# A change to a kernel

A Trainium2 kernel in raw Bass. Each change is traced through the code before it is run; then its result is given, and at the end why.

## The inputs

From the reference program:

~~~python
kernel_name = 'mk_xattn_ffn_d1_seqx_r8_60aa10'
~~~

The reference program's inputs, by name, type and shape:

~~~text
x: float32 [32, 64, 256]
ctx_2048: float32 [32, 64, 256]
mask_BxS2_ik0: int32 [32, 64]
L0_xattn_Wq: float32 [256, 256]
L0_xattn_bq: float32 [256]
L0_xattn_Wk: float32 [256, 256]
L0_xattn_bk: float32 [256]
L0_xattn_Wv: float32 [256, 256]
L0_xattn_bv: float32 [256]
L0_xattn_Wo: float32 [256, 256]
L0_xattn_bo: float32 [256]
L0_xattn_ln_gamma: float32 [256]
L0_xattn_ln_beta: float32 [256]
L0_xattn_residual_scale: float32 []
L0_ffn_gate_w: float32 [8, 256]
L0_ffn_wd: float32 [8, 64, 256]
L0_ffn_bd: float32 [8, 64]
L0_ffn_wu: float32 [8, 256, 64]
L0_ffn_bu: float32 [8, 256]
L0_ffn_ws_d: float32 [64, 256]
L0_ffn_bs_d: float32 [64]
L0_ffn_ws_u: float32 [256, 64]
L0_ffn_bs_u: float32 [256]
~~~

## The kernel

This version passes the check below. Parts that the changes do not touch are left out, as marked.

~~~python
import numpy as np
import concourse.bass as bass
from concourse import mybir
from contextlib import ExitStack
B, S, H = 32, 64, 256
NH, HD = 16, 16
NE, BOT = 8, 64
TOK = B * S
P = 128
KT = H // P
CH = 256
NCH = TOK // CH
TPC = CH // P
BPC = CH // S
PAIRS = NH // 2
PPH = PAIRS // KT
PM = NE * BOT // P
SG = BOT + NE
LN_EPS = 1e-5
SUM_EPS = 1e-8
SCORE_SCALE = 1.0 / float(np.sqrt(HD))
# ... lines 22 to 29 stand in the diff
    ACT = mybir.ActivationFunctionType
    es = ExitStack()
    with es:
        def sb(name, shape, dt=f32):
            return es.enter_context(nc.sbuf_tensor(name, shape, dt))
        def sem(name):
# ... lines 36 to 42 stand in the diff
        wsg_sb = sb("wsg_sb", [P, KT, SG])
# ... lines 44 to 49 stand in the diff
        iota = sb("iota", [P, NE])
        mask_i = sb("mask_i", [P, B], mybir.dt.int32)
        mask_f = sb("mask_f", [P, B])
        e_cap = sb("e_cap", [P, B])
        rs_in, rs, rs2 = sb("rs_in", [P, 1]), sb("rs", [P, 1]), sb("rs2", [P, 1])
        x_sb = sb("x_sb", [P, NCH * TPC * H])
        y_sb = sb("y_sb", [P, NCH * TPC * H])
        ctx_sb = sb("ctx_sb", [P, KT, CH])
        st1, mv1 = sb("st1", [P, TPC, 6]), sb("mv1", [P, TPC, 2])
        ve1, rstd1 = sb("ve1", [P, TPC]), sb("rstd1", [P, TPC])
        nm1, nmr1 = sb("nm1", [P, TPC]), sb("nmr1", [P, TPC])
# ... lines 61 to 78 stand in the diff
        g_sb, gc_sb = sb("g_sb", [P, PM, CH]), sb("gc_sb", [P, PM, CH])
        hs_sb = sb("hs_sb", [P, CH])
        lg_sb = sb("lg_sb", [SG, CH])
        lt_sb, m8 = sb("lt_sb", [P, TPC, NE]), sb("m8", [P, TPC, NE])
        i8 = sb("i8", [P, TPC, NE], mybir.dt.uint32)
        eq0, eq1 = sb("eq0", [P, TPC, NE]), sb("eq1", [P, TPC, NE])
# ... lines 85 to 88 left out
        banks = [es.enter_context(nc.psum_tensor(f"bank{n}", [P, 512], f32)) for n in range(8)]
        b_t, b_q, b_k, b_s, b_pv, b_den, b_o = (banks[0], banks[1], banks[2], banks[3:5], banks[5],
                                                banks[6], banks[7])
        b_t2, b_sg, b_gt, b_d, b_bc, b_u = banks[0], banks[1], banks[2], banks[3:5], banks[5:7], banks[7]
        x0_in, x1_in, xr_in = sem("x0_in"), sem("x1_in"), sem("xr_in")
        ident_in, wq_in, wk_in, wv_in, vec_in = (sem("ident_in"), sem("wq_in"), sem("wk_in"),
                                                 sem("wv_in"), sem("vec_in"))
        mask_in, attn_w_in, ffn_w_in, iota_in = (sem("mask_in"), sem("attn_w_in"), sem("ffn_w_in"),
                                                 sem("iota_in"))
        ctx_in, qbd_in, stored = sem("ctx_in"), sem("qbd_in"), sem("stored")
        zeros_set, pool_const, ones_set, hs_ones, cap_set, rs_set = (
            sem("zeros_set"), sem("pool_const"), sem("ones_set"), sem("hs_ones"), sem("cap_set"),
# ... lines 101 to 107 stand in the diff
        s_psum, e_ready, p_ready = sem("s_psum"), sem("e_ready"), sem("p_ready")
        den_psum, rden_ready, ctxn_ready, o_psum = (sem("den_psum"), sem("rden_ready"),
                                                    sem("ctxn_ready"), sem("o_psum"))
        t_ready, statso_raw, statso = sem("t_ready"), sem("statso_raw"), sem("statso")
        p_veo, p_pwo, xb_ready, coef_o = sem("p_veo"), sem("p_pwo"), sem("xb_ready"), sem("coef_o")
        u_ready, y_ready, stats2_raw, stats2 = (sem("u_ready"), sem("y_ready"), sem("stats2_raw"),
                                                sem("stats2"))
        p_ve2, p_pw2, coef2 = sem("p_ve2"), sem("p_pw2"), sem("coef2")
        h2_ready, t2_psum, h2t_ready = sem("h2_ready"), sem("t2_psum"), sem("h2t_ready")
        sg_psum, lg_ready, lt_psum, lt_ready = (sem("sg_psum"), sem("lg_ready"), sem("lt_psum"),
                                                sem("lt_ready"))
        m8_ready, i8_ready, dl_ready, e2_ready, eq_ready = (sem("m8_ready"), sem("i8_ready"),
                                                            sem("dl_ready"), sem("e2_ready"),
                                                            sem("eq_ready"))
        s12_ready, r1_ready, r2_ready, w_ready, comb_ready = (sem("s12_ready"), sem("r1_ready"),
                                                              sem("r2_ready"), sem("w_ready"),
                                                              sem("comb_ready"))
        ct_psum, ct_ready, hs_ready = sem("ct_psum"), sem("ct_ready"), sem("hs_ready")
        d_psum, bc_psum, g_ready, gc_ready = sem("d_psum"), sem("bc_psum"), sem("g_ready"), sem("gc_ready")
        u_psum, out_ready = sem("u_psum"), sem("out_ready")
        def tile(buf, c, t):
            return buf[:, bass.ds((c * TPC + t) * H, H)]
        def chunk(buf, c):
            return buf[:, bass.ds(c * TPC * H, TPC * H)]
        def held(engine, value):
            return value if isinstance(value, int) else engine.snap(engine.to_reg(value))
        def wait_alone(engine, signal, value, passed):
            engine.wait_ge(passed, 1)
            engine.wait_ge(signal, value)
        block = es.enter_context(nc.Block())
        @block.sync
        def _(sp):
            def load_ctx(c):
                src = ctx_t[0] if isinstance(c, int) and c == 0 else ctx_t[bass.ds(c, 1)]
# ... lines 142 to 153 stand in the diff
            nc.sync.dma_start(xs[:, 0:TPC], xv[:, 0:TPC]).then_inc(x0_in, 16)
            nc.sync.dma_start(ident[:, :], ident_d[:, 0:P]).then_inc(ident_in, 16)
# ... lines 156 to 173 stand in the diff
                                  chunk(y_sb, j).rearrange("p (t d) -> p t d", d=H)).then_inc(stored, 16)
            sp.wait_ge(stored, 16 * NCH)
        @block.tensor
        def _(pe):
            def matmul(o, w, m, first=True, last=True):
                return nc.tensor.matmul(o, w, m, start=first, stop=last)
            def transpose_h(c):
                pe.wait_ge(h_ready, c + 1)
                for k in range(KT):
                    for t in range(TPC):
                        o = k * CH + t * P
                        done = nc.tensor.transpose(b_t[:, o:o + P], h_sb[:, t, k * P:(k + 1) * P],
                                                   ident[:, :])
                done.then_inc(t_psum, 1)
            def project(dst, w, m_sb, done_sem):
                for m in range(KT):
                    for k in range(KT):
                        done = matmul(dst[:, m * CH:(m + 1) * CH], w[:, k, m * P:(m + 1) * P],
                                      m_sb[:, k, :], k == 0, k == KT - 1)
                done.then_inc(done_sem, 1)
            def values(c):
                for b in range(BPC):
                    for k in range(KT):
                        for par in range(2):
                            done = matmul(b_t[S * par:S * par + S, b * P:(b + 1) * P],
# ... lines 199 to 210 stand in the diff
                for hf in range(KT):
                    for j in range(PPH):
                        matmul(b_pv[32 * j:32 * j + 32, (hf * BPC + b) * S:(hf * BPC + b + 1) * S],
                               vbd[:, b, hf * PPH + j, :, :], p_sb[:, b, hf, j, :])
            def denominators(c):
                for j in range(PPH):
                    for hf in range(KT):
                        done = matmul(b_den[32 * j:32 * j + 32, hf * CH:(hf + 1) * CH], ones_bd[:, :],
                                      p_sb[:, :, hf, j, :])
                done.then_inc(den_psum, 1)
            def project_out(c):
                pe.wait_ge(ctxn_ready, c + 1)
                for t in range(TPC):
                    for k in range(KT):
                        done = matmul(b_o[:, t * H:(t + 1) * H], ctxn[:, k, t * P:(t + 1) * P],
                                      wo_sb[:, k, :], k == 0, k == KT - 1)
                done.then_inc(o_psum, 1)
            def queries(c):
                pe.wait_ge(ht_ready, c + 1)
                project(b_q, wq_sb, ht_sb, q_psum)
            def keys_values(c):
# ... lines 232 to 258 stand in the diff
                    for t in range(TPC):
                        o = k * CH + t * P
                        done = nc.tensor.transpose(b_t2[:, o:o + P], h2_sb[:, t, k * P:(k + 1) * P],
                                                   ident[:, :])
                done.then_inc(t2_psum, 1)
            def shared_and_gates(c):
                pe.wait_ge(h2t_ready, c + 1)
                for k in range(KT):
                    done = matmul(b_sg[0:SG, 0:CH], wsg_sb[:, k, :], h2t_sb[:, k, :], k == 0, k == KT - 1)
                done.then_inc(sg_psum, 1)
            def logits_to_tokens(c):
                wait_alone(pe, lg_ready, c + 1, t_psum)
                for t in range(TPC):
                    done = nc.tensor.transpose(b_gt[:, CH + t * NE:CH + (t + 1) * NE],
# ... lines 273 to 279 left out
            def down(c, half):
                for q in range(2):
                    m = 2 * half + q
                    for k in range(KT):
                        done = matmul(b_d[half][:, q * CH:(q + 1) * CH], wdn_sb[:, k, m * P:(m + 1) * P],
                                      h2t_sb[:, k, :], k == 0, k == KT - 1)
                done.then_inc(d_psum, 1)
            def broadcast_combine(c):
                pe.wait_ge(ct_ready, c + 1)
                for half in range(2):
                    for q in range(2):
                        done = matmul(b_bc[half][:, q * CH:(q + 1) * CH], sel_sb[BOT:SG, 2 * half + q, :],
                                      hs_sb[BOT:SG, :])
                    done.then_inc(bc_psum, 1)
            def up(c, t):
                tok = slice(t * P, (t + 1) * P)
                matmul(b_u[:, t * H:(t + 1) * H], hs_sb[0:SG + 1, tok], w5_sb[:, :], True, False)
                for m in range(PM):
                    if t == 0 and m % 2 == 0:
                        pe.wait_ge(gc_ready, 2 * c + m // 2 + 1)
                    done = matmul(b_u[:, t * H:(t + 1) * H], gc_sb[:, m, tok], wup_sb[:, m, :],
                                  False, m == PM - 1)
                return done
            def mix(c, prev, nxt):
                down(c, 0)
                combine_to_rows(c)
                if nxt:
                    transpose_h2(c + 1)
                down(c, 1)
                broadcast_combine(c)
                pe.wait_ge(hs_ready, c + 1)
                if nxt:
                    shared_and_gates(c + 1)
                if prev:
                    pe.wait_ge(out_ready, c)
                up(c, 0)
                if nxt:
                    logits_to_tokens(c + 1)
                up(c, 1).then_inc(u_psum, 1)
            pe.wait_ge(ident_in, 16)
            transpose_h(0)
            pe.wait_ge(wq_in, 16)
            queries(0)
            pe.wait_ge(wk_in, 16)
# ... lines 324 to 340 stand in the diff
            mix(NCH - 1, True, False)
        @block.scalar
        def _(act):
            def normalise(c):
                act.wait_ge(coef1, c + 1)
                for t in range(TPC):
                    done = nc.scalar.activation(h_sb[:, t, :], tile(x_sb, c, t), ACT.Identity,
                                                bias=nmr1[:, t:t + 1], scale=rstd1[:, t:t + 1])
                done.then_inc(h_ready, 1)
            def take_ht(c):
# ... lines 351 to 381 stand in the diff
                    done = nc.scalar.activation(h2_sb[:, t, :], tile(y_sb, c, t), ACT.Identity,
                                                bias=nmr2[:, bass.ds(c * TPC + t, 1)],
                                                scale=rstd2[:, bass.ds(c * TPC + t, 1)])
                done.then_inc(h2_ready, 1)
            def take_h2t(c):
                act.wait_ge(t2_psum, c + 1)
                nc.scalar.activation(h2t_sb[:, :, :].rearrange("p k t -> p (k t)"), b_t2[:, :],
                                     ACT.Copy).then_inc(h2t_ready, 1)
            def gelu_shared(c):
                act.wait_ge(sg_psum, c + 1)
                nc.scalar.activation(hs_sb[0:BOT, :], b_sg[0:BOT, 0:CH], ACT.Gelu,
                                     bias=vec_sb[0:BOT, C_BS:C_BS + 1]).then_inc(hs_ready, 1)
            def gelu(c, half):
                act.wait_ge(d_psum, 2 * c + half + 1)
                for q in range(2):
                    m = 2 * half + q
                    done = nc.scalar.activation(g_sb[:, m, :], b_d[half][:, q * CH:(q + 1) * CH], ACT.Gelu,
                                                bias=vec_sb[:, C_BD + m:C_BD + m + 1])
                done.then_inc(g_ready, 1)
            def mix(c, nxt):
                if nxt:
                    normalise2(c + 1)
                gelu(c, 0)
                gelu(c, 1)
                if nxt:
                    take_h2t(c + 1)
                    act.wait_ge(u_psum, c + 1)
                    gelu_shared(c + 1)
# ... lines 410 to 417 stand in the diff
            nc.scalar.dma_start(wo_sb[:, :, :], wo).then_inc(attn_w_in, 16)
            nc.scalar.dma_start(bo_sb[:, :], bo.partition_broadcast(P)).then_inc(attn_w_in, 16)
            nc.scalar.dma_start(gamma_sb[:, :], gamma.partition_broadcast(P)).then_inc(attn_w_in, 16)
            nc.scalar.dma_start(beta_sb[:, :], beta.partition_broadcast(P)).then_inc(attn_w_in, 16)
# ... lines 422 to 434 stand in the diff
            mix(NCH - 1, False)
        @block.vector
        def _(dve):
            V = nc.vector
            def stats_x(c, n):
                for t in range(TPC):
                    done = V.bn_stats(st1[:, t, :], tile(x_sb, c, t))
                done.then_inc(stats1_raw, 1)
                wait_alone(dve, stats1_raw, n, stats1_raw)
                for t in range(TPC):
                    done = V.bn_aggr(mv1[:, t, :], st1[:, t, :])
                done.then_inc(stats1, 1)
            def cap(c, b):
                dve.wait_ge(e_ready, BPC * c + b + 1)
# ... lines 449 to 464 stand in the diff
                dve.wait_ge(rden_ready, c + 1)
                V.tensor_tensor(ctxn[:, :, :].rearrange("p k t -> p (k t)"), b_pv[:, :], rden[:, :],
# ... lines 467 to 496 stand in the diff
                wait_alone(dve, stats2_raw, c + 1, stats1_raw)
                for t in range(TPC):
                    done = V.bn_aggr(mv2[:, t, :], st2[:, t, :])
                done.then_inc(stats2, 1)
            def attend(c, prev, nxt):
                if nxt:
                    stats_x(c + 1, held(dve, c + 2))
                cap(c, 0)
                cap(c, 1)
                if prev:
# ... lines 507 to 517 stand in the diff
            def choose(c):
                dve.wait_ge(lt_psum, c + 1)
                V.tensor_copy(lt_sb[:, :, :].rearrange("p t e -> p (t e)"),
                              b_gt[:, CH:CH + TPC * NE]).then_inc(lt_ready, 1)
                wait_alone(dve, lt_ready, c + 1, stats1_raw)
                for t in range(TPC):
                    done = V.max(m8[:, t, :], lt_sb[:, t, :])
                done.then_inc(m8_ready, 1)
                dve.wait_ge(m8_ready, c + 1)
                V.tensor_tensor(dl[:, :].unsqueeze(2), m8[:, :, 1:2], m8[:, :, 0:1],
                                ALU.subtract).then_inc(dl_ready, 1)
                for t in range(TPC):
                    done = V.max_index(i8[:, t, :], m8[:, t, :], lt_sb[:, t, :])
                done.then_inc(i8_ready, 1)
                dve.wait_ge(i8_ready, c + 1)
                for n, eq in enumerate((eq0, eq1)):
                    done = V.tensor_tensor(eq[:, :, :], iota[:, :].unsqueeze(1).broadcast_to([P, TPC, NE]),
                                           i8[:, :, n:n + 1].broadcast_to([P, TPC, NE]), ALU.is_equal)
                done.then_inc(eq_ready, 1)
            def combine(c):
                dve.wait_ge(e2_ready, c + 1)
                V.tensor_scalar(s12[:, :], e2[:, :], 1.0, None, ALU.add).then_inc(s12_ready, 1)
                dve.wait_ge(s12_ready, c + 1)
                V.reciprocal(r1[:, :], s12[:, :]).then_inc(r1_ready, 1)
                dve.wait_ge(r1_ready, c + 1)
                V.tensor_tensor(r2[:, :], e2[:, :], r1[:, :], ALU.mult).then_inc(r2_ready, 1)
                dve.wait_ge(r2_ready, c + 1)
                dve.wait_ge(eq_ready, c + 1)
                V.tensor_tensor(w0[:, :, :], eq0[:, :, :], r1[:, :].unsqueeze(2).broadcast_to([P, TPC, NE]),
                                ALU.mult)
                V.tensor_tensor(w1[:, :, :], eq1[:, :, :], r2[:, :].unsqueeze(2).broadcast_to([P, TPC, NE]),
# ... lines 549 to 555 stand in the diff
                    dve.wait_ge(bc_psum, 2 * c + half + 1)
                    dve.wait_ge(g_ready, 2 * c + half + 1)
                    V.tensor_tensor(gc_sb[:, 2 * half:2 * half + 2, :].rearrange("p m t -> p (m t)"),
                                    g_sb[:, 2 * half:2 * half + 2, :].rearrange("p m t -> p (m t)"),
                                    b_bc[half][:, :], ALU.mult).then_inc(gc_ready, 1)
# ... lines 561 to 574 stand in the diff
            for par in range(2):
# ... lines 576 to 582 stand in the diff
            V.tensor_scalar(mask_f[:, :], mask_f[:, :], 0.5, E_HI, ALU.is_gt, ALU.mult).then_inc(cap_set, 1)
            dve.wait_ge(rs_set, 1)
# ... lines 585 to 609 stand in the diff
            def coef_x(c, n):
                wait_alone(pool, stats1, n, pool_const)
                G.tensor_scalar(ve1[:, :].unsqueeze(2), mv1[:, :, 1:2], LN_EPS, 1.0, ALU.add,
                                ALU.mult).then_inc(p_ve1, 1)
                wait_alone(pool, p_ve1, n, pool_const)
                G.tensor_scalar(nm1[:, :].unsqueeze(2), mv1[:, :, 0:1], -1.0, 0.0, ALU.mult,
                                ALU.add).then_inc(p_nm1, 1)
                pool.wait_ge(p_nm1, c + 1)
# ... lines 618 to 642 stand in the diff
                G.tensor_tensor(rstd2[:, bass.ds(c * TPC, TPC)], ve2[:, :], neg_half[:, :],
                                ALU.pow).then_inc(p_pw2, 1)
# ... lines 645 to 661 stand in the diff
                pool.wait_ge(e2_ready, c + 1)
            for n, (dst, value) in enumerate(((neg_half, -0.5), (base_e, float(np.e)))):
                G.memset(dst[:, :], value).then_inc(pool_const, 1)
                pool.wait_ge(pool_const, n + 1)
            coef_x(0, 1)
            pool.wait_ge(coef1, 1)
            attend(0, False, True)
            pool.wait_ge(xr_in, 16)
            pool.wait_ge(attn_w_in, 16 * 4)
# ... lines 671 to 681 stand in the diff
        return w.T.reshape(-1, P, n).transpose(1, 0, 2)
    a = {k: np.asarray(v) for k, v in i.items()}
    d = {}
    d["x"] = a["x"].reshape(TOK, H)
    d["ctx_t"] = a["ctx_2048"].reshape(NCH, CH, KT, P).transpose(0, 3, 2, 1)
    d["mask_t"] = a["mask_BxS2_ik0"].T
    for n in "qko":
# ... lines 689 to 699 stand in the diff
    d["wup"] = a["L0_ffn_wu"].transpose(0, 2, 1).reshape(PM, P, H).transpose(1, 0, 2)
    d["wsu"] = a["L0_ffn_ws_u"].T
    d["bu"] = a["L0_ffn_bu"]
    d["bsu"] = a["L0_ffn_bs_u"].reshape(1, H)
    d["ident_d"] = np.concatenate([np.eye(P, dtype=np.float32),
                                   np.tile(np.arange(NE, dtype=np.float32), (P, 1))], axis=1)
    sel = np.zeros((NE, PM, P), np.float32)
# ... lines 707 to 710 left out
def kernel(**inputs):
# ... lines 712 to 716 left out
    for name in _ORDER:
# ... lines 718 to 720 left out
    args.append(nc.dram_tensor("out_y", (TOK, H), mybir.dt.float32, kind="ExternalOutput").ap())
    xattn_moe(nc, *args)
    r = run_bass_kernel_spmd(nc, [arrays], core_ids=[0])
    return r.results[0]["out_y"].reshape(B, S, H)
~~~

## The check

Each version is built for the chip and then run in the instruction-level simulator with its race detector on. The run must end, and the outputs must be finite and agree with the reference within bounds. A version can fail by a data race, a semaphore race, a deadlock, NaN or inf, wrong values, a read of memory that it has not written, or a refusal by the build. The simulator fills memory that was never written with NaN and refuses most reads of bytes that still belong to an earlier tile. The race detector takes semaphore waits and drains, with what follows from them, as order. Queue order serves between TensorE's matmuls and transposes, except in the row-tile case below; on another engine it does not order a compute instruction's write after an earlier compute instruction's read, whatever the distance. It also counts as data races, when nothing orders them, two engines on one PSUM bank and 32-partition quadrant, reads included; two matmuls from different row tiles of one tiling mode into one bank and quadrant; and two Pool instructions in which different Q7 cores both read or both write the same 16 partitions, the cores being counted from each operand's start partition. A wait on an engine's compute instruction covers its earlier compute instructions. Most reads of SBUF or PSUM bytes last written under another tensor's name are refused, padding included.

## Change 1, to the kernel above

~~~diff
--- before.py
+++ after.py
@@ -22,8 +22,8 @@
 E_HI = float(np.exp(50.0))
 E_LO = float(np.exp(-50.0))
 RES_MAX = 0.3
-C_BQ, C_BK, C_BD, C_BS, C_N = 0, KT, 2 * KT, 2 * KT + PM, 2 * KT + PM + 1
-def xattn_moe(nc, x, ctx_t, mask_t, wq, wk, wv, wo, bv, bo, gamma, beta, rscale, vecs,
+C_BQ, C_BK, C_BV, C_BD, C_BS, C_N = 0, KT, 2 * KT, 3 * KT, 3 * KT + PM, 3 * KT + PM + 1
+def xattn_moe(nc, x, ctx_t, mask_t, wq, wk, wv, wo, bo, gamma, beta, rscale, vecs,
               wdn, wsg, wup, wsu, bu, bsu, ident_d, sel_d, out):
     f32 = mybir.dt.float32
     ALU = mybir.AluOpType
@@ -36,7 +36,6 @@
             return es.enter_context(nc.semaphore(name))
         wq_sb, wk_sb, wo_sb = sb("wq_sb", [P, KT, H]), sb("wk_sb", [P, KT, H]), sb("wo_sb", [P, KT, H])
         wv_sb = sb("wv_sb", [P, KT, 2, P])
-        bv_sb = sb("bv_sb", [P, P])
         bo_sb, gamma_sb, beta_sb = sb("bo_sb", [P, H]), sb("gamma_sb", [P, H]), sb("beta_sb", [P, H])
         vec_sb = sb("vec_sb", [P, C_N])
         wdn_sb = sb("wdn_sb", [P, KT, NE * BOT])
@@ -44,6 +43,7 @@
         wup_sb = sb("wup_sb", [P, PM, H])
         w5_sb = sb("w5_sb", [SG + 1, H])
         ident = sb("ident", [P, P])
+        wobv_sb = sb("wobv_sb", [P, H])
         sel_sb = sb("sel_sb", [SG, PM, P])
         ones_bd = sb("ones_bd", [P, 32])
         neg_half, base_e = sb("neg_half", [P, TPC]), sb("base_e", [P, TPC])
@@ -61,18 +61,18 @@
         h_sb = sb("h_sb", [P, TPC, H])
         ht_sb = sb("ht_sb", [P, KT, CH])
         qt_sb, kt_sb = sb("qt_sb", [P, KT, CH]), sb("kt_sb", [P, KT, CH])
-        qbd = sb("qbd", [P, KT, 2, PPH, CH])
+        qbd = sb("qbd", [P, 2, KT, 2, PPH, CH])
         vbd = sb("vbd", [P, BPC, PAIRS, 2, HD])
         e_sb = sb("e_sb", [P, 2, PAIRS * S])
         p_sb = sb("p_sb", [P, BPC, KT, PPH, S])
         rden = sb("rden", [P, KT * CH])
         ctxn = sb("ctxn", [P, KT, CH])
-        t_sb, u_sb, xb_sb = sb("t_sb", [P, TPC, H]), sb("u_sb", [P, TPC, H]), sb("xb_sb", [P, TPC, H])
+        u_sb = sb("u_sb", [P, TPC, H])
         sto, mvo = sb("sto", [P, TPC, 6]), sb("mvo", [P, TPC, 2])
-        veo, pwo, coef = sb("veo", [P, TPC]), sb("pwo", [P, TPC]), sb("coef", [P, TPC])
+        veo, pwo = sb("veo", [P, TPC]), sb("pwo", [P, TPC])
+        mean_o, coef_d = sb("mean_o", [P, NCH * TPC]), sb("coef_d", [P, NCH * TPC])
         st2, mv2 = sb("st2", [P, TPC, 6]), sb("mv2", [P, TPC, 2])
         ve2, nm2 = sb("ve2", [P, TPC]), sb("nm2", [P, TPC])
-        pw2 = sb("pw2", [P, TPC])
         rstd2, nmr2 = sb("rstd2", [P, NCH * TPC]), sb("nmr2", [P, NCH * TPC])
         h2_sb = sb("h2_sb", [P, TPC, H])
         h2t_sb = sb("h2t_sb", [P, KT, CH])
@@ -101,7 +101,8 @@
             sem("rs_set"))
         stats1_raw, stats1, p_ve1, p_pw1, coef1 = (sem("stats1_raw"), sem("stats1"), sem("p_ve1"),
                                                    sem("p_pw1"), sem("coef1"))
-        p_nm1, p_nm2 = sem("p_nm1"), sem("p_nm2")
+        p_nm1, p_nm2, p_mo = sem("p_nm1"), sem("p_nm2"), sem("p_mo")
+        bias_psum, bias_ready = sem("bias_psum"), sem("bias_ready")
         h_ready, t_psum, ht_ready = sem("h_ready"), sem("t_psum"), sem("ht_ready")
         q_psum, k_psum, v_psum = sem("q_psum"), sem("k_psum"), sem("v_psum")
         qt_ready, kt_ready, vbd_ready = sem("qt_ready"), sem("kt_ready"), sem("vbd_ready")
@@ -142,12 +143,12 @@
                 if not (isinstance(c, int) and c == 0):
                     src = src.rearrange("a p k t -> (a p) k t")
                 nc.sync.dma_start(ctx_sb[:, :, :], src).then_inc(ctx_in, 16)
-            def spread_q(c):
+            def spread_q(c, slot):
                 sp.wait_ge(qt_ready, c + 1)
                 for par in range(2):
                     for j in range(PPH):
                         r = HD * (2 * j + par)
-                        nc.sync.dma_start(qbd[r:r + HD, :, par, j, :],
+                        nc.sync.dma_start(qbd[r:r + HD, slot, :, par, j, :],
                                           qt_sb[r:r + HD, :, :]).then_inc(qbd_in, 16)
             xv = x.rearrange("(n p) d -> p n d", p=P)
             xs = x_sb[:, :].rearrange("p (n d) -> p n d", d=H)
@@ -156,18 +157,23 @@
             nc.sync.dma_start(wq_sb[:, :, :], wq).then_inc(wq_in, 16)
             load_ctx(0)
             nc.sync.dma_start(xs[:, TPC:2 * TPC], xv[:, TPC:2 * TPC]).then_inc(x1_in, 16)
-            sp.wait_ge(zeros_set, 2)
-            spread_q(0)
+            sp.wait_ge(zeros_set, 1)
+            spread_q(0, 0)
             nc.sync.dma_start(xs[:, 2 * TPC:], xv[:, 2 * TPC:]).then_inc(xr_in, 16)
             nc.sync.dma_start(iota[:, :], ident_d[:, P:P + NE]).then_inc(iota_in, 16)
             for dst, src in ((wdn_sb[:, :, :], wdn), (wsg_sb[:, :, :], wsg), (wup_sb[:, :, :], wup),
                              (w5_sb[0:BOT, :], wsu), (w5_sb[BOT:SG, :], bu), (w5_sb[SG:SG + 1, :], bsu),
                              (sel_sb[BOT:SG, :, :], sel_d)):
                 nc.sync.dma_start(dst, src).then_inc(ffn_w_in, 16)
-            with nc.sync.Fori(0, NCH - 1) as i:
-                sp.wait_ge(v_psum, i + 1)
-                load_ctx(i + 1)
-                spread_q(i + 1)
+            def prepare(c, slot):
+                sp.wait_ge(v_psum, c)
+                load_ctx(c)
+                spread_q(c, slot)
+            sp.wait_ge(zeros_set, 2)
+            with nc.sync.Fori(1, NCH - 1, 2) as i:
+                prepare(i, 1)
+                prepare(i + 1, 0)
+            prepare(NCH - 1, 1)
             with nc.sync.Fori(0, NCH) as j:
                 sp.wait_ge(out_ready, j + 1)
                 nc.sync.dma_start(out[bass.ds(j * CH, CH), :].rearrange("(t p) d -> p t d", p=P),
@@ -199,12 +205,12 @@
                                           ctx_sb[:, k, b * S:(b + 1) * S], wv_sb[:, k, par, :],
                                           k == 0, k == KT - 1)
                 done.then_inc(v_psum, 1)
-            def scores(c, b):
+            def scores(b, slot):
                 for hf in range(KT):
                     for par in range(2):
                         done = matmul(b_s[b % 2][S * par:S * par + S, hf * 256:(hf + 1) * 256],
                                       kt_sb[:, hf, b * S:(b + 1) * S],
-                                      qbd[:, hf, par, :, b * S:(b + 1) * S])
+                                      qbd[:, slot, hf, par, :, b * S:(b + 1) * S])
                 done.then_inc(s_psum, 1)
             def weigh(c, b):
                 pe.wait_ge(p_ready, BPC * c + b + 1)
@@ -232,27 +238,32 @@
                 pe.wait_ge(ctx_in, 16 * (c + 1))
                 project(b_k, wk_sb, ctx_sb, k_psum)
                 values(c)
-            def attend(c, prev, nxt):
+            def attend(c, slot, prev, nxt):
                 pe.wait_ge(qbd_in, 16 * 2 * PPH * (c + 1))
                 pe.wait_ge(kt_ready, c + 1)
-                scores(c, 0)
-                scores(c, 1)
+                scores(0, slot)
+                scores(1, slot)
+                if nxt:
+                    transpose_h(c + 1)
                 if prev:
                     project_out(c - 1)
+                if nxt:
+                    queries(c + 1)
                 pe.wait_ge(vbd_ready, c + 1)
                 weigh(c, 0)
-                if nxt:
-                    transpose_h(c + 1)
-                scores(c, 2)
+                scores(2, slot)
                 weigh(c, 1)
-                scores(c, 3)
-                if nxt:
-                    queries(c + 1)
+                scores(3, slot)
                 weigh(c, 2)
                 weigh(c, 3)
                 denominators(c)
                 if nxt:
                     keys_values(c + 1)
+            def bias_through_wo():
+                for k in range(KT):
+                    done = matmul(b_o[:, 0:H], vec_sb[:, C_BV + k:C_BV + k + 1].broadcast_to([P, P]),
+                                  wo_sb[:, k, :], k == 0, k == KT - 1)
+                done.then_inc(bias_psum, 1)
             def transpose_h2(c):
                 pe.wait_ge(h2_ready, c + 1)
                 for k in range(KT):
@@ -324,17 +335,21 @@
             pe.wait_ge(wv_in, 16)
             keys_values(0)
             pe.wait_ge(ones_set, 2)
-            attend(0, False, True)
+            attend(0, 0, False, True)
+            pe.wait_ge(vec_in, 16)
             pe.wait_ge(attn_w_in, 16 * 4)
-            with nc.tensor.Fori(1, NCH - 1) as i:
-                attend(i, True, True)
-            attend(NCH - 1, True, False)
+            bias_through_wo()
+            pe.wait_ge(bias_ready, 1)
+            with nc.tensor.Fori(1, NCH - 1, 2) as i:
+                attend(i, 1, True, True)
+                attend(i + 1, 0, True, True)
+            attend(NCH - 1, 1, True, False)
             pe.wait_ge(ffn_w_in, 16 * 7)
             transpose_h2(0)
             shared_and_gates(0)
             logits_to_tokens(0)
             project_out(NCH - 1)
-            pe.wait_ge(y_ready, NCH)
+            pe.wait_ge(t_ready, NCH)
             mix(0, False, True)
             with nc.tensor.Fori(1, NCH - 1) as j:
                 mix(j, True, True)
@@ -351,31 +366,40 @@
                 act.wait_ge(t_psum, c + 1)
                 nc.scalar.activation(ht_sb[:, :, :].rearrange("p k t -> p (k t)"), b_t[:, :],
                                      ACT.Copy).then_inc(ht_ready, 1)
-            def take_qk(c):
+            def take_q(c):
                 act.wait_ge(q_psum, c + 1)
                 for m in range(KT):
                     done = nc.scalar.activation(qt_sb[:, m, :], b_q[:, m * CH:(m + 1) * CH], ACT.Identity,
                                                 bias=vec_sb[:, C_BQ + m:C_BQ + m + 1])
                 done.then_inc(qt_ready, 1)
+            def take_kv(c):
                 act.wait_ge(k_psum, c + 1)
                 for m in range(KT):
                     done = nc.scalar.activation(kt_sb[:, m, :], b_k[:, m * CH:(m + 1) * CH], ACT.Identity,
                                                 bias=vec_sb[:, C_BK + m:C_BK + m + 1])
                 done.then_inc(kt_ready, 1)
+                act.wait_ge(v_psum, c + 1)
+                for par in range(2):
+                    r = slice(S * par, S * par + S)
+                    done = nc.scalar.activation(vbd[r, :, :, par, :].rearrange("p b q d -> p (b q) d"),
+                                                b_t[r, :].rearrange("p (b d) -> p b d", d=HD), ACT.Copy)
+                done.then_inc(vbd_ready, 1)
             def exp(c, b):
                 act.wait_ge(s_psum, BPC * c + b + 1)
                 nc.scalar.activation(e_sb[:, b % 2, :], b_s[b % 2][:, :], ACT.Exp,
                                      scale=SCORE_SCALE).then_inc(e_ready, 1)
             def attend(c, nxt):
                 exp(c, 0)
+                if nxt:
+                    normalise(c + 1)
                 exp(c, 1)
                 if nxt:
-                    normalise(c + 1)
                     take_ht(c + 1)
+                    take_q(c + 1)
                 exp(c, 2)
                 exp(c, 3)
                 if nxt:
-                    take_qk(c + 1)
+                    take_kv(c + 1)
             def normalise2(c):
                 act.wait_ge(coef2, c + 1)
                 for t in range(TPC):
@@ -410,8 +434,6 @@
             nc.scalar.dma_start(vec_sb[:, :], vecs).then_inc(vec_in, 16)
             nc.scalar.dma_start(wk_sb[:, :, :], wk).then_inc(wk_in, 16)
             nc.scalar.dma_start(wv_sb[:, :, :, :], wv).then_inc(wv_in, 16)
-            nc.scalar.dma_start(bv_sb[0:S, :], bv[0].partition_broadcast(S)).then_inc(mask_in, 16)
-            nc.scalar.dma_start(bv_sb[S:P, :], bv[1].partition_broadcast(S)).then_inc(mask_in, 16)
             nc.scalar.dma_start(mask_i[0:S, :], mask_t).then_inc(mask_in, 16)
             nc.scalar.dma_start(mask_i[S:P, :], mask_t).then_inc(mask_in, 16)
             nc.scalar.dma_start(rs_in[:, :], rscale.partition_broadcast(P)).then_inc(mask_in, 16)
@@ -422,13 +444,14 @@
             normalise(0)
             take_ht(0)
             act.wait_ge(vec_in, 16)
-            take_qk(0)
+            take_q(0)
+            act.wait_ge(hs_ones, 1)
+            take_kv(0)
             with nc.scalar.Fori(0, NCH - 1) as i:
                 attend(i, True)
             attend(NCH - 1, False)
             normalise2(0)
             take_h2t(0)
-            act.wait_ge(hs_ones, 1)
             gelu_shared(0)
             with nc.scalar.Fori(0, NCH - 1) as j:
                 mix(j, True)
@@ -449,16 +472,6 @@
                 V.tensor_scalar(p_sb[:, b, :, :, :].rearrange("p h j s -> p (h j s)"), e_sb[:, b % 2, :],
                                 e_cap[:, bass.ds(c * BPC + b, 1)], E_LO, ALU.min,
                                 ALU.max).then_inc(p_ready, 1)
-            def take_v(c):
-                dve.wait_ge(v_psum, c + 1)
-                for par in range(2):
-                    r = slice(S * par, S * par + S)
-                    done = V.tensor_tensor(
-                        vbd[r, :, :, par, :],
-                        b_t[r, :].rearrange("p (b q d) -> p b q d", b=BPC, d=HD),
-                        bv_sb[r, :].rearrange("p (q d) -> p q d", d=HD).unsqueeze(1).broadcast_to(
-                            [S, BPC, PAIRS, HD]), ALU.add)
-                done.then_inc(vbd_ready, 1)
             def divide(c):
                 dve.wait_ge(den_psum, c + 1)
                 V.reciprocal(rden[:, :], b_den[:, :]).then_inc(rden_ready, 1)
@@ -467,30 +480,32 @@
                                 ALU.mult).then_inc(ctxn_ready, 1)
             def delta_stats(c):
                 dve.wait_ge(o_psum, c + 1)
-                V.tensor_tensor(t_sb[:, :, :], b_o[:, :].rearrange("p (t d) -> p t d", d=H),
-                                bo_sb[:, :].unsqueeze(1).broadcast_to([P, TPC, H]),
+                V.tensor_tensor(chunk(y_sb, c).rearrange("p (t d) -> p t d", d=H),
+                                b_o[:, :].rearrange("p (t d) -> p t d", d=H),
+                                wobv_sb[:, :].unsqueeze(1).broadcast_to([P, TPC, H]),
                                 ALU.add).then_inc(t_ready, 1)
                 wait_alone(dve, t_ready, c + 1, stats1_raw)
                 for t in range(TPC):
-                    done = V.bn_stats(sto[:, t, :], t_sb[:, t, :])
+                    done = V.bn_stats(sto[:, t, :], tile(y_sb, c, t))
                 done.then_inc(statso_raw, 1)
                 wait_alone(dve, statso_raw, c + 1, stats1_raw)
                 for t in range(TPC):
                     done = V.bn_aggr(mvo[:, t, :], sto[:, t, :])
                 done.then_inc(statso, 1)
             def add_delta(c):
-                dve.wait_ge(statso, c + 1)
-                for t in range(TPC):
-                    done = V.scalar_tensor_tensor(u_sb[:, t, :], t_sb[:, t, :], mvo[:, t, 0:1],
+                dve.wait_ge(coef_o, c + 1)
+                for t in range(TPC):
+                    n = bass.ds(c * TPC + t, 1)
+                    done = V.scalar_tensor_tensor(u_sb[:, t, :], tile(y_sb, c, t), mean_o[:, n],
                                                   gamma_sb[:, :], ALU.subtract, ALU.mult)
                 done.then_inc(u_ready, 1)
                 dve.wait_ge(u_ready, c + 1)
-                dve.wait_ge(coef_o, c + 1)
-                for t in range(TPC):
-                    done = V.scalar_tensor_tensor(tile(y_sb, c, t), u_sb[:, t, :], coef[:, t:t + 1],
-                                                  xb_sb[:, t, :], ALU.mult, ALU.add)
+                for t in range(TPC):
+                    n = bass.ds(c * TPC + t, 1)
+                    done = V.scalar_tensor_tensor(tile(y_sb, c, t), u_sb[:, t, :], coef_d[:, n],
+                                                  tile(x_sb, c, t), ALU.mult, ALU.add)
                 done.then_inc(y_ready, 1)
-                wait_alone(dve, y_ready, c + 1, stats1_raw)
+                wait_alone(dve, y_ready, held(dve, c + 1), stats1_raw)
                 for t in range(TPC):
                     done = V.bn_stats(st2[:, t, :], tile(y_sb, c, t))
                 done.then_inc(stats2_raw, 1)
@@ -507,11 +522,7 @@
                     delta_stats(c - 1)
                 cap(c, 2)
                 cap(c, 3)
-                if prev:
-                    add_delta(c - 1)
                 divide(c)
-                if nxt:
-                    take_v(c + 1)
             def take_logits(c):
                 dve.wait_ge(sg_psum, c + 1)
                 V.tensor_copy(lg_sb[BOT:SG, :], b_sg[BOT:SG, 0:CH]).then_inc(lg_ready, 1)
@@ -549,7 +560,7 @@
                                 ALU.mult).then_inc(w_ready, 1)
                 dve.wait_ge(w_ready, c + 1)
                 V.tensor_tensor(comb[:, :, :], w0[:, :, :], w1[:, :, :], ALU.add).then_inc(comb_ready, 1)
-            def mix(c, nxt):
+            def mix(c, nxt, after):
                 dve.wait_ge(ct_psum, c + 1)
                 V.tensor_copy(hs_sb[BOT:SG, :], b_gt[0:NE, 0:CH]).then_inc(ct_ready, 1)
                 for half in range(2):
@@ -561,14 +572,16 @@
                 if nxt:
                     take_logits(c + 1)
                     choose(c + 1)
+                if after:
+                    add_delta(c + 2)
                 dve.wait_ge(u_psum, c + 1)
                 V.tensor_tensor(chunk(y_sb, c), b_u[:, :], chunk(y_sb, c), ALU.add).then_inc(out_ready, 1)
                 if nxt:
                     combine(c + 1)
-            V.memset(qbd[:, 0, :, :, :], 0.0).then_inc(zeros_set, 1)
             dve.wait_ge(x0_in, 16)
             stats_x(0, 1)
-            V.memset(qbd[:, 1, :, :, :], 0.0).then_inc(zeros_set, 1)
+            V.memset(qbd[:, 0, :, :, :, :], 0.0).then_inc(zeros_set, 1)
+            V.memset(qbd[:, 1, :, :, :, :], 0.0).then_inc(zeros_set, 1)
             V.memset(vbd[:, :, :, :, :], 0.0)
             V.memset(ones_bd[:, :], 0.0).then_inc(ones_set, 1)
             dve.wait_ge(ones_set, 1)
@@ -576,7 +589,7 @@
                 done = V.memset(ones_bd[S * par:S * par + S, HD * par:HD * par + HD], 1.0 + SUM_EPS)
             done.then_inc(ones_set, 1)
             V.memset(hs_sb[BOT:P, :], 1.0).then_inc(hs_ones, 1)
-            dve.wait_ge(mask_in, 16 * 5)
+            dve.wait_ge(mask_in, 16 * 3)
             V.tensor_copy(mask_f[:, :], mask_i[:, :]).then_inc(cap_set, 1)
             V.tensor_scalar(rs[:, :], rs_in[:, :], 0.0, RES_MAX, ALU.max, ALU.min).then_inc(rs_set, 1)
             dve.wait_ge(cap_set, 1)
@@ -585,25 +598,28 @@
             V.tensor_tensor(rs2[:, :], rs[:, :], rs[:, :], ALU.mult).then_inc(rs_set, 1)
             dve.wait_ge(cap_set, 2)
             V.tensor_scalar(e_cap[:, :], mask_f[:, :], E_LO, None, ALU.max).then_inc(cap_set, 1)
-            dve.wait_ge(hs_ones, 1)
-            take_v(0)
             dve.wait_ge(x1_in, 16)
             dve.wait_ge(cap_set, 3)
             attend(0, False, True)
             dve.wait_ge(xr_in, 16)
             dve.wait_ge(attn_w_in, 16 * 4)
+            dve.wait_ge(bias_psum, 1)
+            V.tensor_tensor(wobv_sb[:, :], b_o[:, 0:H], bo_sb[:, :], ALU.add).then_inc(bias_ready, 1)
+            dve.wait_ge(bias_ready, 1)
             with nc.vector.Fori(1, NCH - 1) as i:
                 attend(i, True, True)
+            add_delta(0)
             attend(NCH - 1, True, False)
+            add_delta(1)
             take_logits(0)
             delta_stats(NCH - 1)
-            add_delta(NCH - 1)
             dve.wait_ge(iota_in, 16)
             choose(0)
             combine(0)
-            with nc.vector.Fori(0, NCH - 1) as j:
-                mix(j, True)
-            mix(NCH - 1, False)
+            with nc.vector.Fori(0, NCH - 2) as j:
+                mix(j, True, True)
+            mix(NCH - 2, True, False)
+            mix(NCH - 1, False, False)
         @block.gpsimd
         def _(pool):
             G = nc.gpsimd
@@ -618,25 +634,29 @@
                 G.tensor_tensor(rstd1[:, :], ve1[:, :], neg_half[:, :], ALU.pow).then_inc(p_pw1, 1)
                 pool.wait_ge(p_pw1, c + 1)
                 G.tensor_tensor(nmr1[:, :], nm1[:, :], rstd1[:, :], ALU.mult).then_inc(coef1, 1)
-            def x_plus_beta(c):
-                G.tensor_tensor(xb_sb[:, :, :], chunk(x_sb, c).rearrange("p (t d) -> p t d", d=H),
+            def coef_delta(c):
+                pool.wait_ge(h_ready, c + 1)
+                G.tensor_tensor(chunk(x_sb, c).rearrange("p (t d) -> p t d", d=H),
+                                chunk(x_sb, c).rearrange("p (t d) -> p t d", d=H),
                                 beta_sb[:, :].unsqueeze(1).broadcast_to([P, TPC, H]),
                                 ALU.add).then_inc(xb_ready, 1)
-            def coef_delta(c):
                 wait_alone(pool, xb_ready, c + 1, pool_const)
                 pool.wait_ge(statso, c + 1)
                 G.tensor_scalar(veo[:, :].unsqueeze(2), mvo[:, :, 1:2], rs2[:, 0:1], LN_EPS, ALU.mult,
                                 ALU.add).then_inc(p_veo, 1)
                 pool.wait_ge(p_veo, c + 1)
+                G.tensor_copy(mean_o[:, bass.ds(c * TPC, TPC)].unsqueeze(2), mvo[:, :, 0:1]).then_inc(p_mo, 1)
+                pool.wait_ge(p_mo, c + 1)
                 G.tensor_tensor(pwo[:, :], veo[:, :], neg_half[:, :], ALU.pow).then_inc(p_pwo, 1)
-                wait_alone(pool, p_pwo, c + 1, pool_const)
-                G.tensor_scalar(coef[:, :], pwo[:, :], rs[:, 0:1], 0.0, ALU.mult, ALU.add).then_inc(coef_o, 1)
-            def coef_y(c):
-                wait_alone(pool, coef_o, c + 1, pool_const)
-                pool.wait_ge(stats2, c + 1)
+                pool.wait_ge(p_pwo, c + 1)
+                G.tensor_tensor(coef_d[:, bass.ds(c * TPC, TPC)], pwo[:, :],
+                                rs[:, 0:1].broadcast_to([P, TPC]), ALU.mult).then_inc(coef_o, 1)
+                pool.wait_ge(coef_o, c + 1)
+            def coef_y(c, n):
+                wait_alone(pool, stats2, n, pool_const)
                 G.tensor_scalar(ve2[:, :].unsqueeze(2), mv2[:, :, 1:2], LN_EPS, 1.0, ALU.add,
                                 ALU.mult).then_inc(p_ve2, 1)
-                wait_alone(pool, p_ve2, c + 1, pool_const)
+                wait_alone(pool, p_ve2, n, pool_const)
                 G.tensor_scalar(nm2[:, :].unsqueeze(2), mv2[:, :, 0:1], -1.0, 0.0, ALU.mult,
                                 ALU.add).then_inc(p_nm2, 1)
                 pool.wait_ge(p_nm2, c + 1)
@@ -645,17 +665,13 @@
                 pool.wait_ge(p_pw2, c + 1)
                 G.tensor_tensor(nmr2[:, bass.ds(c * TPC, TPC)], nm2[:, :], rstd2[:, bass.ds(c * TPC, TPC)],
                                 ALU.mult).then_inc(coef2, 1)
+                pool.wait_ge(coef2, c + 1)
             def attend(c, prev, nxt):
                 if nxt:
                     coef_x(c + 1, held(pool, c + 2))
                     pool.wait_ge(coef1, c + 2)
                 if prev:
-                    deltas(c - 1)
-            def deltas(c):
-                x_plus_beta(c)
-                coef_delta(c)
-                coef_y(c)
-                pool.wait_ge(coef2, c + 1)
+                    coef_delta(c - 1)
             def exp_difference(c):
                 pool.wait_ge(dl_ready, c + 1)
                 G.tensor_tensor(e2[:, :], base_e[:, :], dl[:, :], ALU.pow).then_inc(e2_ready, 1)
@@ -671,11 +687,17 @@
             pool.wait_ge(rs_set, 2)
             with nc.gpsimd.Fori(1, NCH - 1) as i:
                 attend(i, True, True)
+            coef_y(0, 1)
             attend(NCH - 1, True, False)
-            deltas(NCH - 1)
-            with nc.gpsimd.Fori(0, NCH) as j:
-                exp_difference(j)
-_ORDER = ["x", "ctx_t", "mask_t", "wq", "wk", "wv", "wo", "bv", "bo", "gamma", "beta", "rscale", "vecs",
+            coef_y(1, 2)
+            coef_delta(NCH - 1)
+            exp_difference(0)
+            with nc.gpsimd.Fori(0, NCH - 2) as j:
+                n = held(pool, j + 3)
+                exp_difference(j + 1)
+                coef_y(j + 2, n)
+            exp_difference(NCH - 1)
+_ORDER = ["x", "ctx_t", "mask_t", "wq", "wk", "wv", "wo", "bo", "gamma", "beta", "rscale", "vecs",
           "wdn", "wsg", "wup", "wsu", "bu", "bsu", "ident_d", "sel_d"]
 def _layout(i):
     def rows(w, n):
@@ -689,11 +711,11 @@
         d["w" + n] = rows(a["L0_xattn_W" + n], H)
     wv = rows(a["L0_xattn_Wv"], H).reshape(P, KT, PAIRS, 2, HD)
     d["wv"] = wv.transpose(0, 1, 3, 2, 4).reshape(P, KT, 2, P)
-    d["bv"] = a["L0_xattn_bv"].reshape(PAIRS, 2, HD).transpose(1, 0, 2).reshape(2, P)
     d["bo"], d["gamma"], d["beta"] = a["L0_xattn_bo"], a["L0_xattn_ln_gamma"], a["L0_xattn_ln_beta"]
     d["rscale"] = a["L0_xattn_residual_scale"].reshape(1)
     bs = a["L0_ffn_bs_d"]
     d["vecs"] = np.concatenate([a["L0_xattn_bq"].reshape(KT, P), a["L0_xattn_bk"].reshape(KT, P),
+                                a["L0_xattn_bv"].reshape(KT, P),
                                 a["L0_ffn_bd"].reshape(PM, P), np.concatenate([bs, bs])[None]]).T
     d["wdn"] = rows(a["L0_ffn_wd"].reshape(NE * BOT, H), NE * BOT)
     d["wsg"] = rows(np.concatenate([a["L0_ffn_ws_d"], a["L0_ffn_gate_w"]]), SG)
~~~

### Trace

1. Hunks in order.
 - Constants: C_BV is inserted in `vecs`, and `bv` leaves the arguments.
 - Buffers: `bv_sb`, `t_sb`, `xb_sb`, `coef` and `pw2` go. `wobv_sb`, `mean_o` and `coef_d` arrive, and `qbd` gains two slots.
 - Semaphores: `p_mo`, `bias_psum`, `bias_ready`.
 - Sync: `spread_q` takes a slot, `prepare` runs in a step-2 loop, `zeros_set` is waited at 1 and then 2.
 - PE: `scores` takes a slot, `attend` is reordered, `bias_through_wo` writes bank 7, and the wait before `mix(0)` becomes `t_ready`.
 - ACT: `take_q` and `take_kv` are split, `take_kv` writes `vbd`, and `normalise` moves after `exp(c, 0)`.
 - DVE: `take_v` is removed, `delta_stats` writes `y_sb`, and `add_delta` moves out of `attend`. The head loses `wait_ge(hs_ones, 1)` and `take_v(0)`.
 - Pool: `coef_delta` adds beta in place in `x_sb`, and `coef_y` moves late.
 - Host: `_ORDER` and the layout follow.

2. Space. `qbd` grows from 16 KiB to 32 KiB per partition. The large items (`x_sb` 16, `y_sb` 16, `qbd` 32, `p_sb` 8, four of 4 among `e_sb`, `vbd`, `g_sb` and `gc_sb`, weights about 20, the rest about 30) stay under 150 KiB. The Trainium skill's SBUF page gives about 208 KiB usable, so the build has room.

3. Does a `qbd` slot get overwritten while it is read? The sync loop gives i = 1, 3, 5, so `prepare` runs (1,1), (2,0), ..., (6,0), then (7,1). PE uses the same pairs. `prepare(2, 0)` waits `v_psum` >= 2, which is `values(1)`, issued at the end of `attend(0)` after all `scores` from slot 0. For c = 7, `v_psum` >= 7 is `values(6)` in `attend(5)`, after the reads of slot 1. Closed by the `v_psum` wait.

4. Can `qbd_in` be met by later DMAs? PE waits 128*(c+1) at the top of `attend(c)`. `spread_q(c+1)` needs `qt_ready` c+2, hence `queries(c+1)`, which comes after that wait. The same chain protects `qt_sb`. No mixing of increments.

5. Bank 0 under the new order. `transpose_h(c+1)` waits `h_ready` c+2. `normalise(c+1)` follows `take_kv(c)` on ACT, so the reads of `b_t` are done. `values(c+1)` follows `ht_ready` c+2. For `vbd`, the zeroing memset precedes the `hs_ones` increment on DVE, and ACT waits `hs_ones` >= 1 before `take_kv(0)`. Both hold.

6. Bias path. `bias_through_wo` writes `b_o`, which nobody has used by then. DVE waits `bias_psum`, writes `wobv_sb` and increments `bias_ready`. PE waits that before `project_out(0)`. The two reach these points after `attend(0)`, which needs neither, so no cycle forms.

7. The removed `take_v(0)` carried `dve.wait_ge(v_psum, c + 1)` with c = 0. What did that order? `v_psum` 1 comes from PE after `transpose_h(0)`, which waits `h_ready` 1. That is `normalise(0)` on ACT, which waits `coef1` 1, the last instruction of Pool's `coef_x(0, 1)`. DVE therefore entered `attend(0)` only after `coef_x(0)` and `normalise(0)` had ended. The question is whether another wait replaces it.

8. The new DVE head, in order: `x0_in`; `stats_x(0, 1)`; memsets of both `qbd` slots, `vbd` and `ones_bd`; `ones_set` 1; `hs_ones` increment; `mask_in` 48; own `cap_set` and `rs_set`; `x1_in` 16; `cap_set` 3; `attend(0, False, True)`, whose first act is `stats_x(1, 2)`.
 - `mask_in` DMAs are issued by ACT before `normalise(0)`.
 - The `x1_in` DMA is issued by sync before its first wait on another engine's work: x0, ident, wq, `load_ctx(0)`, x1.
 - `cap_set`, `rs_set` and `ones_set` are DVE's own.
 None of these follows Pool's `coef_x(0)` or ACT's `normalise(0)`.

9. Accesses left unordered. `stats_x(1)` ends in `V.bn_aggr(mv1[:, t, :], st1[:, t, :])`, a write of the single-buffered `mv1`. Pool's `coef_x(0)` reads `mv1[:, :, 1:2]` and `mv1[:, :, 0:1]` after `stats1` >= 1, with nothing from Pool back to DVE. This is a write after a read across two engines with no path.
 Next, Pool passes `wait_ge(coef1, 1)` (its own increment), enters `attend(0)`, and in `coef_x(1, 2)` needs only `stats1` 2 before rewriting `rstd1` and `nmr1`. ACT's `normalise(0)` reads both as scale and bias. Pool holds no `h_ready` wait before those writes, so that pair is open as well.

10. A middle trip for comparison. `stats_x(4)` in `attend(3)` follows `cap(2, 3)`, which waited `e_ready` 12, so `exp(2, 3)`, which follows `normalise(3)`, which waited `coef1` 4. Both pairs are ordered there; only the first trip is bare.

11. `mvo` after moving `add_delta`. DVE formerly waited `coef_o` for each chunk. In the loop, `delta_stats(c)` waits `o_psum` c+1, issued after `transpose_h(c+2)`, which needs `coef1` c+3, and Pool issues that after `coef_delta(c-1)`. Steady trips are ordered. On the last trip `attend(7)` has no `transpose_h`. `delta_stats(6)` writes `mvo`, while `coef_delta(5)` reads it in Pool's `attend(6)` after `coef1` 8. The only new DVE wait is `coef_o` >= 1 in `add_delta(0)`, where 6 would be needed. This pair too appears unordered.

12. Weighing. No cycle and no build fault shows up. The slot, bank and bias changes close. The first fault met is at start-up: `mv1` written by DVE against Pool's read, with `rstd1` and `nmr1` behind it. It rests on a missing path, so a detector based on waits should report it on any timing, even if the numbers come out right. The `mvo` pair at the tail is a second case of the same kind. The forecast is a data race.

Verdict before the run: it fails with a data race (chance of passing: 4 in 100).

### Result

The version failed with a data race.

~~~text
RaceCondition: Single-core race (core 0)
WRITE(mv1) without proper synchronization with prior op READ(mv1) which is Pool instruction #8, but this WRITE is only synchronized with Pool instructions through #4.
Prior Instruction I-1320 :  PL TensorScalarPtr wait:S[stats1]>=1 out=[dt.float32@ve1_set:[[2, 128], [1, 2]]] in=[dt.float32@mv1_set+1:[[4, 128], [2, 2]], 0.00001, 1] op0=AluOpType.add reverse0=False op1=AluOpType.mult reverse1=False apply_transpose=False is_tensor_scalar_addr=False is_scalar_tensor_tensor=False is_tensor_tensor_scan=False negate_second_output=False  update:S[p_ve1]++1
Current Instruction I-947 : DVE BNStatsAggregate wait:S[stats1_raw]>=2 out=[dt.float32@mv1_set:[[4, 128], [1, 2]]] in=[dt.float32@st1_set:[[12, 128], [1, 6]]] 
~~~

## Trying a fix

Step 9 holds: DVE I-947 is `bn_aggr` of `stats_x(1, 2)`, and Pool instruction #8, I-1320, is `coef_x(0, 1)`. `h_ready` 1 also covers `rstd1` and `nmr1`. Step 11 holds too: `mvo` needs `coef_o` 6 and 7; 7 also orders `mv2` in `add_delta(1)` after `coef_y(0, 1)`.

~~~diff
--- before.py
+++ after.py
@@ -601,4 +601,5 @@
             dve.wait_ge(x1_in, 16)
             dve.wait_ge(cap_set, 3)
+            dve.wait_ge(h_ready, 1)
             attend(0, False, True)
             dve.wait_ge(xr_in, 16)
@@ -610,5 +611,7 @@
                 attend(i, True, True)
             add_delta(0)
+            dve.wait_ge(coef_o, NCH - 2)
             attend(NCH - 1, True, False)
+            dve.wait_ge(coef_o, NCH - 1)
             add_delta(1)
             take_logits(0)
~~~

`normalise(0)` follows all of `coef_x(0, 1)` and needs nothing from `attend(0)`, so the first wait orders both pairs without a cycle. Pool reaches `coef_o` 6 on work of the DVE loop, and 7 after `coef_y(0, 1)` and `statso` 7, all issued before the DVE waits. No space is added. The remaining risk is a fault that the first race hid, such as the new loops, the register values or the broadcast weights. A pass is more likely than not. Chance of passing: 80 in 100.

The patched version passed the check.

The run confirms that the three waits together pass the check; none was tested alone, and the patched version was not run on a chip. The patch cures the fault by real order and keeps every part of the change. It gives up some overlap: DVE starts `stats_x(1, 2)` only after `normalise(0)`, `attend(NCH - 1, True, False)` only after `coef_delta(5)`, and `add_delta(1)` only after `coef_delta(6)`. The `mvo` and `mv2` races rest on the code, as no message named them.

## Why change 1 failed

The rule that decides comes from the message: a write needs synchronization with the prior read on another engine. `stats1` orders Pool after DVE only.

Before the change, the head's `take_v(0)` protected these lines through its `v_psum` wait; the copy of V then moved to ACT and took the wait along.

On a chip the hazard is real: the Trainium skill's architecture page calls unsynced concurrent access to one memory a hazard. Whether values would change depends on timing.

The trace in hindsight. The forecast was right, and by the true cause. Steps 7 to 9 decided it and hold. Step 10 holds on a recount: `stats_x(2)` in `attend(1)` is covered by `e_ready` 4 through `normalise(1)`.

The patched version also orders step 9's `rstd1` and `nmr1` and step 11's `mvo`, though no run reported either. The trace missed two pairs at the tail. `delta_stats(7)` rewrites `mvo` with nothing after `coef_delta(6)`, and `add_delta(1)` rewrites `mv2` with nothing after `coef_y(0, 1)`. One wait for `coef_o` 7 serves both.

To carry over. When work moves to another engine or to a later place on its own, list the waits that leave the old place with it. For each single buffer written after that place, look for what still orders the write after the other engine's last read, on the first trip, a middle one and the last.
